# A change to a kernel

A Trainium2 kernel in Tile for eight cores. Each change is traced through the code before it is run; then its result is given, and at the end why.

## The inputs

From the reference program:

~~~python
kernel_name = 'mk_seq_postln_d1_jaxref_r4_b77ff8'
~~~

The reference program's inputs, by name, type and shape, before any split over the cores:

~~~text
L0_attn_x: bfloat16 [4, 1024, 256]
L0_attn_W_in: bfloat16 [256, 1160]
L0_attn_conv_w: bfloat16 [640, 4]
L0_attn_conv_b: bfloat16 [640]
L0_attn_dt_bias: bfloat16 [8]
L0_attn_A_log: bfloat16 [8]
L0_attn_D: bfloat16 [8]
L0_attn_norm_w: bfloat16 [512]
L0_attn_W_out: bfloat16 [512, 256]
L0_ffn_sg: bfloat16 [704, 256]
L0_ffn_su: bfloat16 [704, 256]
L0_ffn_sd: bfloat16 [256, 704]
L0_ffn_rg: bfloat16 [7, 704, 256]
L0_ffn_ru: bfloat16 [7, 704, 256]
L0_ffn_rd: bfloat16 [7, 256, 704]
L0_ffn_wr: bfloat16 [7, 256]
L0_ffn_rb: bfloat16 [7]
~~~

## The kernel

This version passes the check below. Parts that the changes do not touch are left out, as marked.

~~~python
import contextlib
import concourse.bass as bass
import concourse.tile as tile
from concourse import mybir
from concourse.dve_ops import TENSOR_MUL_SAT
from concourse.replica_groups import PhysicalAddress, get_dma_mask_from_physical, logical_to_physical_core_id
F32 = mybir.dt.float32
BF = mybir.dt.bfloat16
I32 = mybir.dt.int32
U32 = mybir.dt.uint32
ACT = mybir.ActivationFunctionType
ALU = mybir.AluOpType
GROUPS = [list(range(8))]
def input_shard_spec():
    return {}
def kernel(tc, ins, outs):
    nc = tc.nc
    V, S, G, T, SP = nc.vector, nc.scalar, nc.gpsimd, nc.tensor, nc.sync
    out = outs[0]
    x_d = ins["L0_attn_x"][:, :, :].flatten_outer_dims()
    with tc.sbuf_pool(name="glob", bufs=1) as gp, tc.psum_pool(name="ps", bufs=1) as pp, contextlib.ExitStack() as stack:
        mstack = contextlib.ExitStack()
        cp = mstack.enter_context(tc.sbuf_pool(name="const", bufs=1))
        bp = mstack.enter_context(tc.sbuf_pool(name="big", bufs=1))
        wp = mstack.enter_context(tc.sbuf_pool(name="work", bufs=2))
        def mm_ps(shape=(128, 512), dt=F32, name="mm"):
            return pp.tile(list(shape), dt, name=name, tag="mm", bufs=4)
        def tp_ps(shape=(128, 512), dt=BF, name="tp"):
            return pp.tile(list(shape), dt, name=name, tag="tp", bufs=2)
        def d_ps(shape=(128, 1024), dt=F32, name="dps"):
            return pp.tile(list(shape), dt, name=name, tag="d", bufs=1)
        mhalf = gp.tile([128, 1], F32, name="mhalf")
        def rsq(dst, src):
            t = wp.tile([128, 1], F32, name="rsqt")
            G.tensor_scalar(out=t[:], in0=src, scalar1=1e-5, scalar2=None, op0=ALU.add)
            G.tensor_tensor(out=dst[:], in0=t[:], in1=mhalf[:], op=ALU.pow)
        ET = mybir.EngineType
        stack.enter_context(contextlib.nullcontext())
        ordered = contextlib.ExitStack()
        ordered.enter_context(tc.manual_schedule(engines={ET.PE, ET.Activation, ET.DVE, ET.Pool}))
        idb = gp.tile([128, 128], BF, name="idb")
        G.memset(idb[:], 1.0)
        G.affine_select(out=idb[:], in_=idb[:], pattern=[[-1, 128]], base=0, channel_multiplier=1, compare_op=ALU.is_equal, fill=0.0)
        cbr = cp.tile([128, 640], BF, name="cbr")
        V.memset(cbr[:], 0.0)
        S.preload_act_table_set("natural_log_exp_and_others")
        pid_sp = SP.partition_id()
        cw = cp.tile([128, 5, 4], BF, name="cw")
        S.dma_start(out=cw[:], in_=ins["L0_attn_conv_w"][:, :].rearrange("(t p) k -> p t k", p=128))
        W = bp.tile([128, 2, 1160], BF, name="W")
        Win = ins["L0_attn_W_in"][:, :].rearrange("(k p) n -> p k n", p=128)
        S.dma_start(out=W[:, :, 512:1160], in_=Win[:, :, 512:1160])
        dtb8 = cp.tile([128, 8], BF, name="dtb8")
        S.dma_start(out=dtb8[:], in_=ins["L0_attn_dt_bias"][:].partition_broadcast(128))
        xt = bp.tile([128, 4, 256], BF, name="xt")
        SP.dma_start(out=xt[:], in_=x_d[bass.ds(pid_sp * 512, 512), :].rearrange("(c p) d -> p c d", p=128))
        hal = cp.tile([3, 256], BF, name="hal")
        hb = (pid_sp // 2) * 1024 + (pid_sp % 2) * 509
        SP.dma_start(out=hal[:], in_=x_d[bass.ds(hb, 3), :])
        pidi = cp.tile([128, 1], U32, name="pidi")
        SP.dma_start(out=pidi[:], in_=nc.partition_id_tensor[:, :].partition_broadcast(128))
        alog = cp.tile([128, 8], BF, name="alog")
        SP.dma_start(out=alog[:], in_=ins["L0_attn_A_log"][:].partition_broadcast(128))
        SP.dma_start(out=cbr[0:1, :], in_=ins["L0_attn_conv_b"][:].unsqueeze(0))
        D8 = cp.tile([128, 8], BF, name="D8")
        SP.dma_start(out=D8[:], in_=ins["L0_attn_D"][:].partition_broadcast(128))
        egu = [gp.tile([128, 8, 1408], BF, name=f"egu{k}") for k in range(2)]
        edn = gp.tile([128, 8, 1536], BF, name="edn")
        hall = gp.tile([128, 8, 256], BF, name="hall")
        SP.dma_start(out=W[:, :, 0:512], in_=Win[:, :, 0:512])
        nas = [bp.tile([128, 2, 1536], BF, name=f"na{i}") for i in range(3)]
# ... lines 72 to 74 left out
        shared = [ins[k] for k in ("L0_ffn_sg", "L0_ffn_su", "L0_ffn_sd")]
        def own_load(i, a, dst, part):
            if i == 2:
                SP.dma_start(out=dst.rearrange("p (k i) -> p k i", k=2)[:, :, 0:704], in_=a.rearrange("(k p) i -> p k i", p=128))
            elif part == 0:
                SP.dma_start(out=dst.rearrange("p (t h) -> p t h", t=6)[:, 0:5, :], in_=a[0:640, :].rearrange("(t p) h -> p t h", p=128))
            else:
                SP.dma_start(out=dst.rearrange("p (t h) -> p t h", t=6)[0:64, 5, :], in_=a[640:704, :])
        order = [(0, 0), (1, 0), (0, 1), (1, 1), (2, 0)]
        for i, part in order:
            own_load(i, shared[i], nas[i][:, 0, :], part)
        for i, part in order:
            own_load(i, routed[i], nas[i][:, bass.ds(d7, 1), :].squeeze(1), part)
        ga, ua = (nas[i][:, 0, :].rearrange("p (t h) -> p t h", t=6) for i in range(2))
        da = nas[2][:, 0, :].rearrange("p (k i) -> p k i", k=2)
        Wo = bp.tile([128, 4, 256], BF, name="Wo")
        SP.dma_start(out=Wo[:], in_=ins["L0_attn_W_out"][:, :].rearrange("(k p) n -> p k n", p=128))
        nw = cp.tile([128, 4], BF, name="nw")
        SP.dma_start(out=nw[:], in_=ins["L0_attn_norm_w"][:].rearrange("(k p) -> p k", p=128))
        V.memset(mhalf[:], -0.5)
        onesb = gp.tile([128, 128], BF, name="onesb")
        V.memset(onesb[:], 1.0)
        rb8 = gp.tile([128, 8], BF, name="rb8")
        V.memset(rb8[:], -1e30)
        SP.dma_start(out=rb8[:, 0:7], in_=ins["L0_ffn_rb"][:].partition_broadcast(128))
        wr = gp.tile([128, 256], BF, name="wr")
        V.memset(wr[:], 0.0)
        SP.dma_start(out=wr[0:7, :], in_=ins["L0_ffn_wr"][:, :])
        pio = cp.tile([128, 1], I32, name="pio")
        G.iota(pio[:], pattern=[[0, 1]], base=0, channel_multiplier=1)
        iof = gp.tile([128, 8], F32, name="iof")
        G.iota(iof[:], pattern=[[1, 8]], base=0, channel_multiplier=0, allow_small_or_imprecise_dtypes=True)
        hio3 = cp.tile([128, 8, 128], BF, name="hio")
        hio = hio3[:]
        G.iota(hio, pattern=[[1, 8], [0, 128]], base=0, channel_multiplier=0, allow_small_or_imprecise_dtypes=True)
        mgu = [gp.tile([128, 11, 128], BF, name=f"mgu{k}") for k in range(2)]
        mdn = gp.tile([128, 6, 256], BF, name="mdn")
        G.memset(mdn[64:128, 5, :], 0.0)
        idf = cp.tile([128, 128], F32, name="idf")
        G.tensor_copy(out=idf[:], in_=idb[:])
        e127 = cp.tile([128, 128], F32, name="e127")
        G.memset(e127[:], 1.0)
        G.affine_select(out=e127[:], in_=e127[:], pattern=[[0, 128]], base=-127, channel_multiplier=1, compare_op=ALU.is_equal, fill=0.0)
        maskt = cp.tile([128, 4, 128], BF, name="maskt")
        G.memset(maskt[:], 0.0)
        G.affine_select(out=maskt[:], in_=maskt[:], pattern=[[0, 4], [1, 128]], base=0, channel_multiplier=-1, compare_op=ALU.is_ge, fill=-1e38)
        pb = cp.tile([128, 7], I32, name="pb")
        sh_and = dict(op0=ALU.arith_shift_right, op1=ALU.bitwise_and)
        V.tensor_scalar(out=pb[:, 0:1], in0=pio[:], scalar1=7, scalar2=None, op0=ALU.bitwise_and)
        V.tensor_scalar(out=pb[:, 1:2], in0=pio[:], scalar1=3, scalar2=3, **sh_and)
        V.tensor_scalar(out=pb[:, 2:3], in0=pio[:], scalar1=5, scalar2=None, op0=ALU.arith_shift_right)
        V.tensor_scalar(out=pb[:, 3:4], in0=pio[:], scalar1=3, scalar2=None, op0=ALU.bitwise_and)
        V.tensor_scalar(out=pb[:, 4:5], in0=pio[:], scalar1=3, scalar2=1, **sh_and)
        V.tensor_scalar(out=pb[:, 5:6], in0=pio[:], scalar1=4, scalar2=1, **sh_and)
        V.tensor_scalar(out=pb[:, 6:7], in0=pio[:], scalar1=2, scalar2=1, **sh_and)
        pf = cp.tile([128, 7], F32, name="pf")
        V.tensor_copy(out=pf[:], in_=pb[:])
        mO, m23 = pf[:, 4:5], pf[:, 5:6]
        pinv = cp.tile([128, 2], F32, name="pinv")
        V.tensor_scalar(out=pinv[:], in0=pf[:, 4:6], scalar1=-1.0, scalar2=1.0, op0=ALU.mult, op1=ALU.add)
        mE, m01 = pinv[:, 0:1], pinv[:, 1:2]
        qs = cp.tile([128, 2], F32, name="qs")
        V.scalar_tensor_tensor(out=qs[:, 0:1], in0=pf[:, 2:3], scalar=2.0, in1=pf[:, 6:7], op0=ALU.mult, op1=ALU.add)
        V.scalar_tensor_tensor(out=qs[:, 1:2], in0=pf[:, 1:2], scalar=-100.0, in1=qs[:, 0:1], op0=ALU.mult, op1=ALU.add)
        m4 = cp.tile([128, 4], F32, name="m4")
        chm = cp.tile([128, 4], F32, name="chm")
        chA = cp.tile([128, 4], F32, name="chA")
        chB = cp.tile([128, 4], F32, name="chB")
        V.tensor_scalar(out=m4[:], in0=iof[:, 0:4], scalar1=pf[:, 3:4], scalar2=None, op0=ALU.is_equal)
        V.tensor_scalar(out=chm[:], in0=iof[:, 0:4], scalar1=pf[:, 2:3], scalar2=None, op0=ALU.is_equal)
        V.tensor_scalar(out=chA[:], in0=chm[:], scalar1=m23, scalar2=-1.0, op0=ALU.mult, op1=ALU.mult)
        V.tensor_scalar(out=chB[:], in0=chm[:], scalar1=m01, scalar2=None, op0=ALU.mult)
        d8 = cp.tile([128, 8], F32, name="d8")
        V.tensor_scalar(out=d8[:], in0=iof[:], scalar1=pf[:, 0:1], scalar2=None, op0=ALU.is_equal)
        xT = bp.tile([128, 2, 516], BF, name="xT")
# ... lines 150 to 152 left out
        cwf = cp.tile([128, 5, 4], F32, name="cwf")
        V.tensor_copy(out=cwf[:], in_=cw[:])
        dg = bp.tile([128, 5, 4, 128], BF, name="dg")
        def diag(ts, eng):
            for t in ts:
                for k in range(4):
                    if eng is S:
                        S.activation(out=dg[:, t, k, :], in_=idb[:], func=ACT.Copy, scale=cwf[:, t, k:k + 1])
                    else:
                        eng.tensor_scalar(out=dg[:, t, k, :], in0=idb[:], scalar1=cwf[:, t, k:k + 1], scalar2=None, op0=ALU.mult)
# ... lines 163 to 165 left out
        Wdt = cp.tile([128, 2, 4, 8], BF, name="Wdt")
        for kt in range(2):
            V.tensor_copy(out=Wdt[:, kt], in_=W[:, kt, 1152:1160].unsqueeze(1).to_broadcast([128, 4, 8]))
        for kt in range(2):
# ... lines 170 to 177 left out
        t8 = cp.tile([128, 8], F32, name="t8")
        dtb = cp.tile([128, 1], F32, name="dtb")
        V.tensor_tensor(out=t8[:], in0=d8[:], in1=dtb8[:], op=ALU.mult)
        V.reduce_sum(out=dtb[:], in_=t8[:], axis=mybir.AxisListType.X)
        pidh = cp.tile([128, 1], I32, name="pidh")
        half = cp.tile([128, 1], F32, name="half")
        hm = cp.tile([3, 256], BF, name="hm")
        ph = tp_ps(shape=(128, 2, 4), name="htp")
        V.tensor_scalar(out=pidh[:], in0=pidi[:].bitcast(I32), scalar1=1, scalar2=None, op0=ALU.bitwise_and)
        V.tensor_copy(out=half[:], in_=pidh[:])
        V.tensor_scalar(out=hm[:], in0=hal[:], scalar1=half[0:3, :], scalar2=None, op0=ALU.mult)
        def ct(name, dt=F32):
            return cp.tile([128, 128], dt, name=name)
        Xc = bp.tile([128, 5, 516], BF, name="Xc")
        def inproj_ch(t):
            px = mm_ps(name="pxc")
            for kt in range(2):
                T.matmul(px[:], lhsT=W[:, kt, 512 + 128 * t:640 + 128 * t], rhs=xT[:, kt, 3:515], start=(kt == 0), stop=(kt == 1))
            if t not in (2, 3):
                S.activation(out=Xc[:, t, 3:515], in_=px[:], func=ACT.Copy)
            return px
        av = ct("av")
        S.activation(out=av[:], in_=pdt[:], func=ACT.Abs, bias=dtb[:])
        vp = ct("vp")
        V.tensor_scalar(out=vp[:], in0=pdt[:], scalar1=dtb[:], scalar2=0.0, op0=ALU.add, op1=ALU.max)
        ee = ct("ee")
        S.activation(out=ee[:], in_=av[:], func=ACT.Exp, scale=-1.0)
        lnw = ct("lnw")
        S.activation(out=lnw[:], in_=ee[:], func=ACT.Ln, bias=1.0)
        t8b = cp.tile([128, 8], F32, name="t8b")
        alg = cp.tile([128, 1], F32, name="alg")
        V.tensor_tensor(out=t8b[:], in0=d8[:], in1=alog[:], op=ALU.mult)
        V.reduce_sum(out=alg[:], in_=t8b[:], axis=mybir.AxisListType.X)
        eA = cp.tile([128, 1], F32, name="eA")
        S.activation(out=eA[:], in_=alg[:], func=ACT.Exp)
        inproj_ch(4)
        inproj_ch(0)
        for kt in range(2):
            T.transpose(ph[:, kt, 0:3], hm[:, kt * 128:(kt + 1) * 128], idb[0:3, 0:3])
        V.tensor_copy(out=xT[:, :, 0:3], in_=ph[:, :, 0:3])
# ... lines 218 to 224 left out
        ue = ct("ue")
        V.tensor_scalar(out=ue[:], in0=ee[:], scalar1=-0.5, scalar2=1.0, op0=ALU.mult, op1=ALU.add)
        V.tensor_mul(out=ue[:], in0=ue[:], in1=ee[:])
        V.tensor_max(out=ue[:], in0=ue[:], in1=lnw[:])
        dt = ct("dt")
        V.tensor_add(out=dt[:], in0=ue[:], in1=vp[:])
        cum = ct("cum")
        V.tensor_tensor_scan(out=cum[:], data0=dt[:], data1=vp[:], initial=0.0, op0=ALU.add, op1=ALU.max)
        negA = cp.tile([128, 1], F32, name="negA")
        V.tensor_scalar(out=negA[:], in0=eA[:], scalar1=-1.0, scalar2=None, op0=ALU.mult)
        cend = cp.tile([128, 1], F32, name="cend")
        V.tensor_scalar(out=cend[:], in0=cum[:, 127:128], scalar1=negA[:], scalar2=None, op0=ALU.mult)
        ec = ct("ec")
        S.activation(out=ec[:], in_=cum[:], func=ACT.Exp, scale=negA[:])
        dec = ct("dec")
        S.activation(out=dec[:], in_=cum[:], func=ACT.Exp, scale=eA[:], bias=cend[:])
        S.preload_act_table_set("silu_and_others")
        V.tensor_copy(out=Xc[:, :, 0:3], in_=phx[:, :, 0:3])
        V.tensor_copy(out=Xc[:, 2, 3:515], in_=pxc2[:])
        V.tensor_copy(out=Xc[:, 3, 3:515], in_=pxc3[:])
        rm = cp.tile([128, 4], F32, name="rm")
        V.tensor_scalar(out=rm[:], in0=iof[:, 0:4], scalar1=pf[:, 1:2], scalar2=None, op0=ALU.is_equal)
        t4 = ct("t4")
        V.tensor_scalar(out=t4[:], in0=dt[:], scalar1=rm[:, 1:2], scalar2=None, op0=ALU.mult)
        V.scalar_tensor_tensor(out=t4[:], in0=ec[:], scalar=rm[:, 0:1], in1=t4[:], op0=ALU.mult, op1=ALU.add)
        V.tensor_mul(out=dec[:], in0=dec[:], in1=dt[:])
        V.scalar_tensor_tensor(out=t4[:], in0=dec[:], scalar=rm[:, 2:3], in1=t4[:], op0=ALU.mult, op1=ALU.add)
        tm = cp.tile([128, 4, 4, 8], F32, name="tm")
        cd = cp.tile([128, 4, 4], F32, name="cd")
        cpd = cp.tile([128, 4, 4], F32, name="cpd")
        def wtrans(dst, blocks, eng):
            ps = mm_ps(shape=(128, 1024), dt=BF, name="wtp")
            off = 0
            np_ = 128
            for (a, n) in blocks:
                kk, mp = a.shape[0], a.shape[1]
                np_ = min(np_, mp)
                T.transpose(ps[0:mp, off:off + n], a, idb[0:kk, 0:kk])
                off += n
            if eng is S:
                S.activation(out=dst, in_=ps[0:np_, 0:off], func=ACT.Copy)
            else:
                V.tensor_copy(out=dst, in_=ps[0:np_, 0:off])
        def wtrans_gu(kt, e0, e1):
            hs = slice(kt * 128, kt * 128 + 128)
            wtrans(mgu[kt][:, 0:8, :].rearrange("p a b -> p (a b)"), [(w[:, j, hs], 128) for j in range(4) for w in (ga, ua)], e0)
            wtrans(mgu[kt][:, 8:11, :].rearrange("p a b -> p (a b)"), [(w[:, 4, hs], 128) for w in (ga, ua)] + [(w[0:64, 5, hs], 64) for w in (ga, ua)], e1)
        def wtrans_dn():
            wtrans(mdn[:, 0:4, :].rearrange("p a b -> p (a b)"), [(da[:, k, i * 128:(i + 1) * 128], 128) for i in range(4) for k in (0, 1)], V)
            wtrans(mdn[:, 4, :], [(da[:, k, 512:640], 128) for k in (0, 1)], V)
            wtrans(mdn[0:64, 5, :], [(da[:, k, 640:704], 128) for k in (0, 1)], V)
        zs = bp.tile([128, 4, 512], BF, name="zs")
        xs = bp.tile([128, 4, 512], BF, name="xs")
        pc4 = bp.tile([128, 4, 4, 128], BF, name="pc4")
        bcs, cT, gsb, bT = pc4[:, 0], pc4[:, 1], pc4[:, 2], pc4[0:64, 3]
        xdt = bp.tile([128, 4, 512], BF, name="xdt")
        xw = bp.tile([128, 4, 512], BF, name="xw")
        hl = bp.tile([128, 4, 256], F32, name="hl")
        hbuf = bp.tile([128, 256], BF, name="hbuf")
        cTs = bp.tile([128, 4, 4, 128], BF, name="cTs")
        Mt = bp.tile([128, 4, 8, 128], BF, name="Mt")
        Ms = [Mt[:, c] for c in range(4)]
        def conv(c, mid=None):
            pbc = tp_ps(shape=(128, 128), dt=F32, name="pbc")
            T.matmul(pbc[:], lhsT=onesb[:], rhs=cbr[:, 512:640], start=True, stop=False)
            for k in range(4):
                T.matmul(pbc[:], lhsT=Xc[:, 4, 128 * c + k:128 * c + k + 128], rhs=dg[:, 4, k, :], start=False, stop=(k == 3))
            px = mm_ps(name="px")
            T.matmul(px[:], lhsT=onesb[:], rhs=cbr[:, 0:512], start=True, stop=False, skip_group_check=True)
            for t in range(4):
                if t == 2 and mid:
                    mid()
                for k in range(4):
                    T.matmul(px[:, 128 * t:128 * t + 128], lhsT=Xc[:, t, 128 * c + k:128 * c + k + 128], rhs=dg[:, t, k, :], start=False, stop=(k == 3), skip_group_check=True)
            S.activation(out=bcs[:, c, :], in_=pbc[:], func=ACT.Silu)
            S.activation(out=xs[:, c, :], in_=px[:], func=ACT.Silu)
        def zproj(c):
            pz = mm_ps(name="pz")
            for kt in range(2):
                T.matmul(pz[:], lhsT=xT[:, kt, 3 + 128 * c:131 + 128 * c], rhs=W[:, kt, 0:512], start=(kt == 0), stop=(kt == 1))
            S.activation(out=zs[:, c, :], in_=pz[:], func=ACT.Silu)
        def decay(c):
            halves = [d_ps()] if c % 2 == 0 else [mm_ps(name="dm0"), mm_ps(name="dm1")]
            for hh in range(2):
                o = halves[0][:, hh * 512:hh * 512 + 512] if c % 2 == 0 else halves[hh][:]
                T.matmul(o, lhsT=lhc[:, c, :], rhs=rhD[:, 4 * hh:4 * hh + 4, :].rearrange("p a b -> p (a b)"), start=True, stop=False)
                T.matmul(o, lhsT=idb[:], rhs=maskt[:].rearrange("p a b -> p (a b)"), start=False, stop=True)
            for i, t in enumerate(halves):
                w = 1024 // len(halves)
                S.activation(out=Ms[c].rearrange("p h t -> p (h t)")[:, i * w:(i + 1) * w], in_=t[:], func=ACT.Exp)
        def mulM(c):
            V.tensor_tensor(out=Ms[c], in0=Ms[c], in1=gsb[:, c, :].unsqueeze(1).to_broadcast([128, 8, 128]), op=ALU.mult)
        def post1(c):
            pb_ = tp_ps(shape=(128, 128), name="bctp")
            T.transpose(pb_[:], bcs[:, c, :], idb[:])
            V.tensor_copy(out=bT[:, c, :], in_=pb_[0:64, :])
            V.tensor_copy(out=cT[0:64, c, :], in_=pb_[64:128, :])
            V.tensor_copy(out=cT[64:128, c, :], in_=pb_[64:128, :])
        def state(c):
            pst = mm_ps(shape=(128, 256), name="pst")
            T.matmul(pst[0:64, :], lhsT=bcs[:, c, 0:64], rhs=xw[:, c, 0:256], start=True, stop=True)
            T.matmul(pst[64:128, :], lhsT=bcs[:, c, 0:64], rhs=xw[:, c, 256:512], start=True, stop=True)
            if c == 0:
                V.tensor_copy(out=hl[:, 1, :], in_=pst[:])
            else:
                hv = wp.tile([128, 256], F32, name="hv")
                V.tensor_tensor(out=hv[:].rearrange("p (h d) -> p h d", h=4), in0=hl[:, c, :].rearrange("p (h d) -> p h d", h=4), in1=cd[:, c, :].unsqueeze(2).to_broadcast([128, 4, 64]), op=ALU.mult)
                V.tensor_tensor(out=(hl[:, c + 1, :] if c < 3 else hbuf[:]), in0=hv[:], in1=pst[:], op=ALU.add)
        def scores(c):
            pg = tp_ps(shape=(128, 128), dt=F32, name="pg")
            T.matmul(pg[:], lhsT=bT[:, c, :], rhs=cT[0:64, c, :], start=True, stop=True)
            V.tensor_copy(out=gsb[:, c, :], in_=pg[:])
        def scaled_c(c):
            pe_ = mm_ps(name="pec")
            T.matmul(pe_[:], lhsT=selE[:, 2 * c:2 * c + 2, :].rearrange("p a b -> p (a b)"), rhs=ecd[:].rearrange("p a b -> p (a b)"), start=True, stop=True)
            V.tensor_tensor(out=cTs[:, c], in0=pe_[:].rearrange("p (h t) -> p h t", h=4), in1=cT[:, c, :].unsqueeze(1).to_broadcast([128, 4, 128]), op=ALU.mult)
        def xwt(c):
            G.tensor_tensor(out=xw[:, c, :].rearrange("p (h d) -> p h d", h=8), in0=xs[:, c, :].rearrange("p (h d) -> p h d", h=8), in1=tm[:, c, 2, :].unsqueeze(2).to_broadcast([128, 8, 64]), op=ALU.mult)
        hcs = xT[:].rearrange("p k n -> p (k n)")[:, 0:1024].rearrange("p (c n) -> p c n", c=4)
        def hstart(c):
            if c == 0:
                V.tensor_scalar(out=hcs[:, 0, :], in0=hall[:, bass.ds((pid_v // 2) * 2, 1), :].squeeze(1), scalar1=half[:], scalar2=None, op0=ALU.mult)
                return
            hv2 = wp.tile([128, 256], F32, name="hv")
            eng = V if c == 1 else G
            eng.tensor_tensor(out=hv2[:].rearrange("p (h d) -> p h d", h=4), in0=hcs[:, 0, :].rearrange("p (h d) -> p h d", h=4), in1=cpd[:, c, :].unsqueeze(2).to_broadcast([128, 4, 64]), op=ALU.mult)
            eng.tensor_tensor(out=hcs[:, c, :], in0=hv2[:], in1=hl[:, c, :], op=ALU.add)
        def wt1():
            wtrans_gu(1, S, S)
            return cc.remote_dma_broadcast_einops(egu[1][:], mgu[1][:].rearrange("p a b -> p (a b)"), remote_sem=cc.sems[1], **bc)
        def wt2():
            return cc.remote_dma_broadcast_einops(edn[:], mdn[:].rearrange("p a b -> p (a b)"), remote_sem=cc.sems[2], **bc)
        ecd = cp.tile([128, 4, 128], BF, name="ecd")
        selE = cp.tile([128, 8, 64], BF, name="selE")
        delta = cp.tile([128, 8, 128], BF, name="delta")
        rhD = delta
        lhc = cp.tile([128, 4, 128], BF, name="lhc")
        hi, lo, pc, vr = (ct(n, BF) for n in ("hi", "lo", "pc", "vr"))
        dd_ = cp.tile([128, 8, 128], BF, name="ddiag")
        nwf = cp.tile([128, 4], F32, name="nwf")
        Wos = Wo
        G.tensor_scalar(out=delta[:], in0=hio, scalar1=pf[:, 0:1], scalar2=None, op0=ALU.is_equal)
        G.tensor_tensor(out=dd_[:], in0=idb[:].unsqueeze(1).to_broadcast([128, 8, 128]), in1=D8[:].unsqueeze(2).to_broadcast([128, 8, 128]), op=ALU.mult)
# ... lines 368 to 370 left out
        def xdtt(c):
            G.tensor_tensor(out=xdt[:, c, :].rearrange("p (h d) -> p h d", h=8), in0=xs[:, c, :].rearrange("p (h d) -> p h d", h=8), in1=tm[:, c, 1, :].unsqueeze(2).to_broadcast([128, 8, 64]), op=ALU.mult)
        def tmT():
            ptm = mm_ps(shape=(128, 128), name="ptm")
            T.transpose(ptm[:], t4[:], idf[:])
            V.tensor_copy(out=tm[:].rearrange("p c r h -> p (c r h)"), in_=ptm[:])
# ... lines 377 to 379 left out
        V.tensor_scalar(out=hi[:], in0=cum[:], scalar1=negA[:], scalar2=None, op0=ALU.mult)
        V.scalar_tensor_tensor(out=lo[:], in0=cum[:], scalar=negA[:], in1=hi[:], op0=ALU.mult, op1=ALU.subtract)
        V.tensor_scalar(out=pc[:], in0=hi[:], scalar1=mE, scalar2=None, op0=ALU.mult)
        V.scalar_tensor_tensor(out=pc[:], in0=lo[:], scalar=mO, in1=pc[:], op0=ALU.mult, op1=ALU.add)
        V.tensor_scalar(out=vr[:], in0=pc[:], scalar1=m01, scalar2=m23, op0=ALU.mult, op1=ALU.add)
        V.tensor_tensor(out=rhD[:], in0=delta[:], in1=vr[:].unsqueeze(1).to_broadcast([128, 8, 128]), op=ALU.mult)
# ... lines 386 to 392 left out
        V.tensor_copy(out=cd[0:64], in_=pcd3[0:64, :, 0:4])
        V.tensor_copy(out=cd[64:128], in_=pcd3[64:128, :, 4:8])
        for c in range(4):
            V.tensor_scalar(out=lhc[:, c, :], in0=pc[:], scalar1=chA[:, c:c + 1], scalar2=chB[:, c:c + 1], op0=ALU.mult, op1=ALU.add)
        pid_v = V.partition_id()
        V.tensor_copy(out=cpd[:, 1, :], in_=cd[:, 0, :])
        V.tensor_mul(out=cpd[:, 2, :], in0=cpd[:, 1, :], in1=cd[:, 1, :])
        V.tensor_mul(out=cpd[:, 3, :], in0=cpd[:, 2, :], in1=cd[:, 2, :])
        V.tensor_scalar(out=selE[:], in0=hio[:, :, 0:64], scalar1=qs[:, 1:2], scalar2=None, op0=ALU.is_equal)
        xwt(2)
        conv(3)
# ... lines 404 to 413 left out
        zproj(3)
        S.preload_act_table_set("natural_log_exp_and_others")
        state(3)
        n2 = cc.remote_dma_broadcast_einops(hall[:], hbuf[:], remote_sem=cc.sems[3], **bc)
# ... lines 418 to 423 left out
        G.tensor_tensor(out=Wos[:], in0=Wo[:], in1=nw[:].unsqueeze(2).to_broadcast([128, 4, 256]), op=ALU.mult)
# ... lines 425 to 430 left out
        mulM(0)
        post1(2)
        post1(3)
        decay(2)
        scores(2)
        scaled_c(2)
        decay(3)
        mulM(1)
        hstart(0)
        scores(3)
        scaled_c(3)
        n4 = wt1()
        S.preload_act_table_set("silu_and_others")
        x1f = gp.tile([128, 4, 256], F32, name="x1f")
        x1b = gp.tile([128, 4, 256], BF, name="x1b")
        x1l = W[:].rearrange("p k n -> p (k n)")[:, 1024:2048].rearrange("p (c n) -> p c n", c=4)
        x1T = gp.tile([128, 2, 512], BF, name="x1T")
        x1lT = W[:].rearrange("p k n -> p (k n)")[:, 0:1024].rearrange("p (k n) -> p k n", k=2)
        yzs = [None] * 4
        pys = [None] * 4
        rss = [None] * 4
        yTs = [None] * 4
        def y_a(c):
            pt = None
            if c % 2 == 1:
                pt = d_ps(shape=(128, 2, 512), name="py")
                ptv = [pt[:, hh, 0:256] for hh in range(2)]
            else:
                ptv = [mm_ps(shape=(128, 256), name=f"pyh{hh}")[:] for hh in range(2)]
            for hh in range(2):
                for n, (l, r) in enumerate(((dd_, xs), (Ms[c], xdt))):
                    for h4 in range(4):
                        h = 4 * hh + h4
                        T.matmul(ptv[hh][:, h4 * 64:h4 * 64 + 64], lhsT=l[:, h, :], rhs=r[:, c, h * 64:h * 64 + 64], start=(n == 0 and h4 == 0), stop=False, skip_group_check=True)
            for h4 in range(4):
                for hh in range(2):
                    T.matmul(ptv[hh][:, h4 * 64:h4 * 64 + 64], lhsT=cTs[64 * hh:64 * hh + 64, c, h4, :], rhs=hcs[64 * hh:64 * hh + 64, c, h4 * 64:h4 * 64 + 64], start=False, stop=True, skip_group_check=True)
            pys[c] = (pt, ptv)
        def y_z(c):
            pt, ptv = pys[c]
            yz = yzs[c] = wp.tile([128, 512], BF, name="yz")
            if c % 2 == 1:
                V.tensor_tensor(out=yz[:].rearrange("p (a b) -> p a b", a=2), in0=pt[:, :, 0:256], in1=zs[:, c, :].rearrange("p (a b) -> p a b", a=2), op=ALU.mult)
            else:
                for hh in range(2):
                    V.tensor_tensor(out=yz[:, hh * 256:hh * 256 + 256], in0=ptv[hh], in1=zs[:, c, hh * 256:hh * 256 + 256], op=ALU.mult)
        def y_b(c):
            yz = yzs[c]
            ss = wp.tile([128, 1], F32, name="ss")
            sq = wp.tile([128, 512], BF, name="sq", bufs=1)
            pyt = tp_ps(shape=(128, 4, 128), name="pyt")
            for k in range(4):
                T.transpose(pyt[:, k, :], yz[:, k * 128:(k + 1) * 128], idb[:])
            yT = yTs[c] = wp.tile([128, 4, 128], BF, name="yT")
            S.activation(out=yT[:], in_=pyt[:], func=ACT.Copy)
            S.activation(out=sq[:], in_=yz[:], func=ACT.Square, scale=512.0 ** -0.5, accum_out=ss[:])
            rss[c] = wp.tile([128, 1], F32, name="rs")
            rsq(rss[c], ss[:])
        def y_c(c):
            po = mm_ps(shape=(128, 256), name="po")
            for k in range(4):
                T.matmul(po[:], lhsT=yTs[c][:, k, :], rhs=Wos[:, k, :], start=(k == 0), stop=(k == 3))
            r1 = wp.tile([128, 256], F32, name="r1")
            V.scalar_tensor_tensor(out=r1[:], in0=po[:], scalar=rss[c][:], in1=xt[:, c, :], op0=ALU.mult, op1=ALU.add)
            bs = wp.tile([128, 6], F32, name="bs")
            V.bn_stats(out=bs[:], in_=r1[:])
            mv = wp.tile([128, 2], F32, name="mv")
            V.bn_aggr(out=mv[:], in_=bs[:])
            rstd = wp.tile([128, 1], F32, name="rstd")
            rsq(rstd, mv[:, 1:2])
            return r1, mv, rstd
        def y_d(c, r1, mv, rstd):
            V.tensor_scalar(out=x1f[:, c, :], in0=r1[:], scalar1=mv[:, 0:1], scalar2=rstd[:], op0=ALU.subtract, op1=ALU.mult)
            eng = G if c < 3 else V
            if c < 3:
                S.activation(out=x1b[:, c, :], in_=x1f[:, c, :], func=ACT.Copy)
            else:
                V.tensor_copy(out=x1b[:, c, :], in_=x1f[:, c, :])
            eng.tensor_tensor(out=x1l[:, c, :], in0=x1f[:, c, :], in1=x1b[:, c, :], op=ALU.subtract)
        def y_e(c):
            ps = tp_ps(shape=(128, 4, 128), name="x1tp")
            for n, src in enumerate((x1b, x1l)):
                for kt in range(2):
                    T.transpose(ps[:, 2 * n + kt, :], src[:, c, kt * 128:(kt + 1) * 128], idb[:])
            for n, dst in enumerate((x1T, x1lT)):
                if c < 3:
                    S.activation(out=dst[:, :, c * 128:(c + 1) * 128], in_=ps[:, 2 * n:2 * n + 2, :], func=ACT.Copy)
                else:
                    V.tensor_copy(out=dst[:, :, c * 128:(c + 1) * 128], in_=ps[:, 2 * n:2 * n + 2, :])
        wrT = gp.tile([128, 2, 8], BF, name="wrT")
        def wr_t():
            ps = tp_ps(shape=(128, 2, 128), name="wrtp")
            for kt in range(2):
                T.transpose(ps[:, kt, :], wr[:, kt * 128:(kt + 1) * 128], idb[:])
            V.tensor_copy(out=wrT[:], in_=ps[:, :, 0:8])
        lg = gp.tile([128, 4, 8], F32, name="lg")
        mx = gp.tile([128, 4, 8], F32, name="mx")
        mi = gp.tile([128, 4, 8], U32, name="mi")
        def top2(c):
            pl = tp_ps(shape=(128, 8), dt=F32, name="pl")
            for n, src in enumerate((x1T, x1lT)):
                for kt in range(2):
                    T.matmul(pl[:], lhsT=src[:, kt, c * 128:(c + 1) * 128], rhs=wrT[:, kt, :], start=(n == 0 and kt == 0), stop=(n == 1 and kt == 1))
            V.tensor_tensor(out=lg[:, c, :], in0=pl[:], in1=rb8[:], op=ALU.add)
            V.max(out=mx[:, c, :], in_=lg[:, c, :])
            V.max_index(out=mi[:, c, :], in_max=mx[:, c, :], in_values=lg[:, c, :])
        def fill(n):
            wf = mm_ps(name="fill")
            for _ in range(n):
                T.matmul(wf[:].rearrange("p (a b) -> p a b", a=4), lhsT=idb[:], rhs=idb[:].unsqueeze(1).to_broadcast([128, 4, 128]), start=True, stop=True)
        hstart(1)
        hstart(2)
# ... lines 543 to 546 left out
        y_a(1)
        y_z(1)
        y_b(0)
        y_a(2)
        mulM(3)
        y_z(2)
        y_b(1)
        ln0 = y_c(0)
        y_a(3)
        y_z(3)
        y_b(2)
        ln1 = y_c(1)
        y_d(0, *ln0)
        y_b(3)
        ln2 = y_c(2)
        wtrans_dn()
        y_d(1, *ln1)
        wr_t()
        y_e(0)
        ln3 = y_c(3)
        y_d(2, *ln2)
        n1 = wt2()
        fill(3)
        y_e(1)
        fill(2)
        y_d(3, *ln3)
        top2(0)
        y_e(2)
        fill(2)
        top2(1)
        top2(2)
        y_e(3)
        fill(2)
        top2(3)
        tri = gp.tile([128, 128], BF, name="tri")
        G.memset(tri[:], 1.0)
        G.affine_select(out=tri[:], in_=tri[:], pattern=[[1, 128]], base=0, channel_multiplier=-1, compare_op=ALU.is_gt, fill=0.0)
        z8 = gp.tile([128, 8], F32, name="z8")
        G.memset(z8[:], 0.0)
        io16 = gp.tile([128, 1024], mybir.dt.float16, name="io16")
        G.iota(io16[:], pattern=[[1, 1024]], base=0, channel_multiplier=0, allow_small_or_imprecise_dtypes=True)
        mstack.close()
        ep = stack.enter_context(tc.sbuf_pool(name="moe", bufs=1))
        wp = stack.enter_context(tc.sbuf_pool(name="work2", bufs=2))
        cc.wait_inc(cc.sems[0], n0, acquire=[egu[0][:]])
        cc.wait_inc(cc.sems[1], n4, acquire=[egu[1][:]])
        hTe = [ep.tile([128, 6, 512], BF, name=f"hTe{i}") for i in range(2)]
        for i in range(2):
            G.memset(hTe[i][64:128, 5, :], 0.0)
        ys = [[ep.tile([128, 512], BF, name=f"ys{i}{kt}") for kt in range(2)] for i in range(2)]
# ... lines 597 to 599 left out
        oall = ep.tile([128, 8, 1024], BF, name="oall")
# ... lines 601 to 608 left out
        hT = ep.tile([128, 6, 512], BF, name="hT")
        wg = gu[7]
        Xe = ep.tile([128, 7, 2, 512], BF, name="Xe")
        Pes = {}
        def shared_gu(j):
# ... lines 614 to 616 left out
            sg = wp.tile([128, 512], BF, name="sgs")
            if j < 5:
                put = mm_ps(name="put")
                for kt in range(2):
                    T.matmul(put[:], lhsT=wg[kt][:, 2 * j + 1, :], rhs=x1T[:, kt, :], start=(kt == 0), stop=(kt == 1))
                S.activation(out=sg[:], in_=pgt[:], func=ACT.Silu)
                return lambda: V.tensor_tensor(out=hT[:, j, :], in0=sg[:], in1=put[:], op=ALU.mult)
            S.activation(out=sg[0:64, :], in_=pgt[0:64, :], func=ACT.Silu)
            return lambda: V.tensor_tensor(out=hT[0:64, 5, :], in0=sg[0:64, :], in1=pgt[64:128, :], op=ALU.mult)
        def counts(e):
            eng_ = V
            r = nc.values_load(cI[0:1, e:e + 1], engines=[ET.PE, ET.Activation, ET.DVE] + ([ET.Pool] if eng_ is G else []), min_val=1, max_val=512, skip_runtime_bounds_check_because="a token count of 512 rows, floored at one")
            for eng in (T, S, V) + ((G,) if eng_ is G else ()):
                eng.move_shape([eng.shape_register(e)], [[(1, r)]])
            Pe = Pes[e] = wp.tile([128, 4, 512], BF, name="Pe", bufs=3)
            rv = eng_.shape_register(e)
            for c in range(4):
                eng_.tensor_scalar(out=Pe[:, c, :].shape_from_register(rv), in0=io16[:, 0:512].shape_from_register(rv), scalar1=rke[:, c, e:e + 1], scalar2=None, op0=ALU.is_equal)
        def gather(e, kts=(0, 1)):
            Pe, rt, rs_ = Pes[e], T.shape_register(e), S.shape_register(e)
            for kt in kts:
                px = tp_ps(dt=F32, name="px")
                for c in range(4):
                    T.matmul(px[:].shape_from_register(rt), lhsT=x1b[:, c, kt * 128:(kt + 1) * 128], rhs=Pe[:, c, :].shape_from_register(rt), start=(c == 0), stop=(c == 3))
                S.activation(out=Xe[:, e, kt, :].shape_from_register(rs_), in_=px[:].shape_from_register(rs_), func=ACT.Copy)
        B48 = [128, 4, 8]
        mif = ep.tile([128, 4, 2], F32, name="mif")
        V.tensor_copy(out=mif[:], in_=mi[:, :, 0:2])
        ohs = []
        for k in range(2):
            oh = ep.tile([128, 4, 8], F32, name=f"oh{k}")
            V.tensor_tensor(out=oh[:], in0=iof[:].unsqueeze(1).to_broadcast(B48), in1=mif[:, :, k:k + 1].to_broadcast(B48), op=ALU.is_equal)
            ohs.append(oh)
        mb = ep.tile([128, 4, 8], BF, name="mb")
        V.tensor_tensor(out=mb[:], in0=ohs[0][:], in1=ohs[1][:], op=ALU.add)
# ... lines 652 to 657 left out
        rk = ep.tile([128, 5, 8], F32, name="rk")
        V.tensor_copy(out=rk[:], in_=pr[:])
        cI = ep.tile([1, 8], I32, name="cI")
        cO = ep.tile([1, 8], I32, name="cO")
        V.tensor_scalar(out=cI[:], in0=rk[0:1, 4, :], scalar1=1.0, scalar2=None, op0=ALU.max)
        rke = ep.tile([128, 4, 8], F32, name="rke")
        V.scalar_tensor_tensor(out=rke[:], in0=rk[:, 0:4, :], scalar=1.0, in1=mb[:], op0=ALU.add, op1=ALU.mult)
        V.tensor_scalar(out=rke[:], in0=rke[:], scalar1=-1.0, scalar2=None, op0=ALU.add)
# ... lines 666 to 669 left out
        incl = ep.tile([128, 8], F32, name="incl")
        V.tensor_tensor_scan(out=incl[:], data0=rk[:, 4, :], data1=z8[:], initial=0.0, op0=ALU.add, op1=ALU.add)
        offs = ep.tile([128, 8], F32, name="offs")
        V.tensor_tensor(out=offs[:], in0=incl[:], in1=rk[:, 4, :], op=ALU.subtract)
        V.tensor_copy(out=cO[:], in_=offs[0:1, :])
# ... lines 675 to 680 left out
        st = ep.tile([128, 4, 8], F32, name="st")
        th = ep.tile([128, 4], F32, name="th")
        sk = [ep.tile([128, 4, 8], F32, name=f"sk{k}") for k in range(2)]
        slot = [ep.tile([128, 4], F32, name=f"slot{k}") for k in range(2)]
        wk2 = [ep.tile([128, 4], F32, name=f"wk{k}") for k in range(2)]
        Pk = [ep.tile([128, 4, 1024], BF, name=f"P{k}") for k in range(2)]
        PT = ep.tile([128, 8, 512], BF, name="PT")
        def slots():
            V.tensor_tensor(out=st[:], in0=rk[:, 0:4, :], in1=offs[:].unsqueeze(1).to_broadcast(B48), op=ALU.add)
            V.tensor_tensor(out=th[:].unsqueeze(2), in0=mx[:, :, 0:1], in1=mx[:, :, 1:2], op=ALU.subtract)
            S.activation(out=th[:], in_=th[:], func=ACT.Tanh, scale=0.5)
            for k in range(2):
                V.tensor_tensor(out=sk[k][:], in0=st[:], in1=ohs[k][:], op=ALU.mult)
                V.reduce_sum(out=slot[k][:], in_=sk[k][:], axis=mybir.AxisListType.X)
                V.tensor_scalar(out=wk2[k][:], in0=th[:], scalar1=(0.5, -0.5)[k], scalar2=0.5, op0=ALU.mult, op1=ALU.add)
        def onehots(c):
            for k in range(2):
                V.tensor_scalar(out=Pk[k][:, c, :], in0=io16[:], scalar1=slot[k][:, c:c + 1], scalar2=wk2[k][:, c:c + 1], op0=ALU.is_equal, op1=ALU.mult)
            G.tensor_tensor(out=Pk[0][:, c, :], in0=Pk[0][:, c, :], in1=Pk[1][:, c, :], op=ALU.add)
        def combine(c):
            ps = tp_ps(shape=(128, 8, 128), name="ptp")
            for sl in range(8):
                T.transpose(ps[:, sl, :], Pk[0][:, c, sl * 128:sl * 128 + 128], idb[:])
            if c % 2:
                S.activation(out=PT[:, :, c * 128:(c + 1) * 128], in_=ps[:], func=ACT.Copy)
            else:
                V.tensor_copy(out=PT[:, :, c * 128:(c + 1) * 128], in_=ps[:])
        SW = 1536
        YT = [ep.tile([128, SW], BF, name=f"YT{kt}") for kt in range(2)]
        oreg = {}
        def pair(i):
            if i % 3 == 0:
                t = d_ps(name="bgu")
                return t[:, 0:512], t[:, 512:1024]
            return mm_ps(name="bg")[:], mm_ps(name="bu")[:]
        def gate_up(e, j):
            rt, rs_, rv = T.shape_register(e), S.shape_register(e), V.shape_register(e)
            h = hTe[e % 2]
            bg, bu = pair(e * 6 + j)
            for kt in range(2):
                T.matmul(bg.shape_from_register(rt), lhsT=gu[e][kt][:, 2 * j, :], rhs=Xe[:, e, kt, :].shape_from_register(rt), start=(kt == 0), stop=(kt == 1))
            if j < 5:
                for kt in range(2):
                    T.matmul(bu.shape_from_register(rt), lhsT=gu[e][kt][:, 2 * j + 1, :], rhs=Xe[:, e, kt, :].shape_from_register(rt), start=(kt == 0), stop=(kt == 1))
                up, rows = bu, slice(0, 128)
            else:
                up, rows = bg[64:128, :], slice(0, 64)
            sg = wp.tile([128, 512], BF, name="sgd", bufs=3)
            S.activation(out=sg[rows, :].shape_from_register(rs_), in_=bg[rows, :].shape_from_register(rs_), func=ACT.Silu)
            V.custom_op(TENSOR_MUL_SAT, out=h[rows, j, :].shape_from_register(rv), in0=sg[rows, :].shape_from_register(rv), in1=up.shape_from_register(rv), s0=3.0e38, s1=-3.0e38)
        def down(e, kt, eng):
            rt = T.shape_register(e)
            h = hTe[e % 2]
            if kt == 0:
                oreg[e] = nc.values_load(cO[0:1, e:e + 1], engines=[ET.DVE if e > 4 else ET.Pool], min_val=0, max_val=1024, skip_runtime_bounds_check_because="a running sum of 1024 slots")
            yd = tp_ps(dt=F32, name="yd")
            for j in range(6):
                T.matmul(yd[:].shape_from_register(rt), lhsT=dn[e][:, j, kt * 128:(kt + 1) * 128], rhs=h[:, j, :].shape_from_register(rt), start=(j == 0), stop=(j == 5))
            if e == 6:
                return yd
            copy_y(e, kt, eng, yd)
        def place_y(e, kt):
            (V if e > 4 else G).tensor_copy(out=YT[kt][:, bass.ds(oreg[e], 512)], in_=ys[e % 2][kt][:])
        def copy_y(e, kt, eng, yd, place=True):
            rs_, rv = S.shape_register(e), V.shape_register(e)
            yt = ys[e % 2][kt]
            if eng is S:
                S.activation(out=yt[:].shape_from_register(rs_), in_=yd[:].shape_from_register(rs_), func=ACT.Copy)
            else:
                V.tensor_copy(out=yt[:].shape_from_register(rv), in_=yd[:].shape_from_register(rv))
            if place:
                place_y(e, kt)
        Ys = ep.tile([128, 8, 256], BF, name="Ys")
        accs = [None] * 4
        def shared_down(c):
            accs[c] = mm_ps(shape=(128, 256), name="acc")
            for j in range(6):
                kk = 128 if j < 5 else 64
                T.matmul(accs[c][:], lhsT=hT[0:kk, j, c * 128:(c + 1) * 128], rhs=dn[7][0:kk, j, :], start=(j == 0), stop=False)
        def part(c, half):
            for sl in range(4 * half, 4 * half + 4):
                T.matmul(accs[c][:], lhsT=PT[:, sl, c * 128:(c + 1) * 128], rhs=Ys[:, sl, :], start=False, stop=(sl == 7))
        def unslot(half, engs, later=False):
            ps = d_ps(shape=(128, 2, 2, 2, 256), dt=BF, name="ytp")
            for q in range(2):
                for s2 in range(2):
                    for kt in range(2):
                        sl = 4 * half + 2 * q + s2
                        T.transpose(ps[:, q, 0, s2, kt * 128:kt * 128 + 128], YT[kt][:, sl * 128:sl * 128 + 128], idb[:])
            def copies():
                for q, eng in enumerate(engs):
                    o = Ys[:, 4 * half + 2 * q:4 * half + 2 * q + 2, :]
                    if eng is S:
                        S.activation(out=o, in_=ps[:, q, 0], func=ACT.Copy)
                    else:
                        V.tensor_copy(out=o, in_=ps[:, q, 0])
            if later:
                return copies
            copies()
        slots()
        for e in range(7):
            for j in range(6):
                gate_up(e, j)
                if j == 0 and e < 5:
                    gather(e + 2, (0,))
                if j == 1 and e > 0:
                    down(e - 1, 0, S)
                if j == 2 and e < 5:
                    gather(e + 2, (1,))
                if j == 3 and e > 0:
                    down(e - 1, 1, S)
                if j == 3 and e < 4:
                    counts(e + 3)
                if j == 4 and e < 3:
                    shared_gu(e + 3)()
                if j == 2 and e < 4:
                    onehots(e)
                if j == 5 and e >= 2 and e < 6:
                    combine(e - 2)
        shared_down(0)
        ucopy = unslot(0, (S, S), True)
        yd0 = down(6, 0, S)
        yd1 = down(6, 1, V)
        copy_y(6, 0, S, yd0, False)
        copy_y(6, 1, V, yd1, False)
        ucopy()
        place_y(6, 0)
        place_y(6, 1)
        shared_down(1)
        unslot(1, (V, S))
        part(0, 0)
        def to_rank0(slots_, src, sem, dst):
            for arm in tc.SwitchCoreId([ET.Pool, ET.SP], n=128):
                rank = arm.logical % 8
                phys = [logical_to_physical_core_id(arm.logical - rank + r) for r in range(8)]
                masks = [get_dma_mask_from_physical(p, phys[0]) for p in phys]
                if rank:
                    pa = PhysicalAddress.from_phys(phys[0])
                    cc.remote_dma(slots_[:, rank, :], src, remote_sem=sem, pid=pa.pnc, routing_id=pa.rid, dma_engine_mask=masks[rank])
                else:
                    cc.wait_inc(sem, sum(bin(m).count("1") for m in masks[1:]), acquire=[slots_])
                    SP.dma_start(out=dst, in_=slots_)
        ov = oall[:].rearrange("p r f -> p (r f)").rearrange("p (c r d) -> p c r d", c=4, r=8)
        def scatter(c):
# ... lines 825 to 830 left out
            r2 = wp.tile([128, 256], F32, name="r2")
            V.tensor_tensor(out=r2[:], in0=acc[:], in1=x1f[:, c, :], op=ALU.add)
            bs = wp.tile([128, 6], F32, name="bs")
            V.bn_stats(out=bs[:], in_=r2[:])
            mv = wp.tile([128, 2], F32, name="mv")
            V.bn_aggr(out=mv[:], in_=bs[:])
            rstd = wp.tile([128, 1], F32, name="rstd")
            rsq(rstd, mv[:, 1:2])
            return r2, mv, rstd
        def finish(c, r2, mv, rstd):
            V.tensor_scalar(out=ov[:, c, 0], in0=r2[:], scalar1=mv[:, 0:1], scalar2=rstd[:], op0=ALU.subtract, op1=ALU.mult)
            dst = out[:, :, :].flatten_outer_dims().rearrange("(r c p) d -> c p r d", r=8, p=128)[c]
            to_rank0(ov[:, c], ov[:, c, 0], so_[c], dst)
        ln = scatter(0)
        for c in range(1, 4):
# ... lines 846 to 851 left out
~~~

## The check

Each version is built for the chip and then run in the instruction-level simulator with its race detector on. The run must end, and the outputs must be finite and agree with the reference within bounds. A version can fail by a data race, a semaphore race, a deadlock, NaN or inf, wrong values, a read of memory that it has not written, or a refusal by the build. The simulator fills memory that was never written with NaN and refuses most reads of bytes that still belong to an earlier tile. Tile gives a tile its slot at its first write; tiles of one tag take their slots in the order in which the code first writes them, while other ready work may be reordered; a deadlock over slots is found when the kernel is built.

## Change 1, to the kernel above

~~~diff
--- before.py
+++ after.py
@@ -29,11 +29,11 @@
             return pp.tile(list(shape), dt, name=name, tag="tp", bufs=2)
         def d_ps(shape=(128, 1024), dt=F32, name="dps"):
             return pp.tile(list(shape), dt, name=name, tag="d", bufs=1)
-        mhalf = gp.tile([128, 1], F32, name="mhalf")
-        def rsq(dst, src):
+        epst = gp.tile([128, 1], F32, name="epst")
+        def rsq(dst, src, scale=1.0):
             t = wp.tile([128, 1], F32, name="rsqt")
-            G.tensor_scalar(out=t[:], in0=src, scalar1=1e-5, scalar2=None, op0=ALU.add)
-            G.tensor_tensor(out=dst[:], in0=t[:], in1=mhalf[:], op=ALU.pow)
+            S.activation(out=t[:], in_=src, func=ACT.Ln, bias=epst[:], scale=scale)
+            S.activation(out=dst[:], in_=t[:], func=ACT.Exp, scale=-0.5)
         ET = mybir.EngineType
         stack.enter_context(contextlib.nullcontext())
         ordered = contextlib.ExitStack()
@@ -91,7 +91,7 @@
         SP.dma_start(out=Wo[:], in_=ins["L0_attn_W_out"][:, :].rearrange("(k p) n -> p k n", p=128))
         nw = cp.tile([128, 4], BF, name="nw")
         SP.dma_start(out=nw[:], in_=ins["L0_attn_norm_w"][:].rearrange("(k p) -> p k", p=128))
-        V.memset(mhalf[:], -0.5)
+        V.memset(epst[:], 1e-5)
         onesb = gp.tile([128, 128], BF, name="onesb")
         V.memset(onesb[:], 1.0)
         rb8 = gp.tile([128, 8], BF, name="rb8")
@@ -270,9 +270,9 @@
             wtrans(mgu[kt][:, 0:8, :].rearrange("p a b -> p (a b)"), [(w[:, j, hs], 128) for j in range(4) for w in (ga, ua)], e0)
             wtrans(mgu[kt][:, 8:11, :].rearrange("p a b -> p (a b)"), [(w[:, 4, hs], 128) for w in (ga, ua)] + [(w[0:64, 5, hs], 64) for w in (ga, ua)], e1)
         def wtrans_dn():
-            wtrans(mdn[:, 0:4, :].rearrange("p a b -> p (a b)"), [(da[:, k, i * 128:(i + 1) * 128], 128) for i in range(4) for k in (0, 1)], V)
-            wtrans(mdn[:, 4, :], [(da[:, k, 512:640], 128) for k in (0, 1)], V)
-            wtrans(mdn[0:64, 5, :], [(da[:, k, 640:704], 128) for k in (0, 1)], V)
+            wtrans(mdn[:, 0:4, :].rearrange("p a b -> p (a b)"), [(da[:, k, i * 128:(i + 1) * 128], 128) for i in range(4) for k in (0, 1)], S)
+            wtrans(mdn[:, 4, :], [(da[:, k, 512:640], 128) for k in (0, 1)], S)
+            wtrans(mdn[0:64, 5, :], [(da[:, k, 640:704], 128) for k in (0, 1)], S)
         zs = bp.tile([128, 4, 512], BF, name="zs")
         xs = bp.tile([128, 4, 512], BF, name="xs")
         pc4 = bp.tile([128, 4, 4, 128], BF, name="pc4")
@@ -440,7 +440,6 @@
         scores(3)
         scaled_c(3)
         n4 = wt1()
-        S.preload_act_table_set("silu_and_others")
         x1f = gp.tile([128, 4, 256], F32, name="x1f")
         x1b = gp.tile([128, 4, 256], BF, name="x1b")
         x1l = W[:].rearrange("p k n -> p (k n)")[:, 1024:2048].rearrange("p (c n) -> p c n", c=4)
@@ -482,30 +481,27 @@
             for k in range(4):
                 T.transpose(pyt[:, k, :], yz[:, k * 128:(k + 1) * 128], idb[:])
             yT = yTs[c] = wp.tile([128, 4, 128], BF, name="yT")
+            S.activation(out=sq[:], in_=yz[:], func=ACT.Square, accum_out=ss[:])
             S.activation(out=yT[:], in_=pyt[:], func=ACT.Copy)
-            S.activation(out=sq[:], in_=yz[:], func=ACT.Square, scale=512.0 ** -0.5, accum_out=ss[:])
             rss[c] = wp.tile([128, 1], F32, name="rs")
-            rsq(rss[c], ss[:])
+            rsq(rss[c], ss[:], 1.0 / 512)
         def y_c(c):
             po = mm_ps(shape=(128, 256), name="po")
             for k in range(4):
                 T.matmul(po[:], lhsT=yTs[c][:, k, :], rhs=Wos[:, k, :], start=(k == 0), stop=(k == 3))
-            r1 = wp.tile([128, 256], F32, name="r1")
-            V.scalar_tensor_tensor(out=r1[:], in0=po[:], scalar=rss[c][:], in1=xt[:, c, :], op0=ALU.mult, op1=ALU.add)
-            bs = wp.tile([128, 6], F32, name="bs")
-            V.bn_stats(out=bs[:], in_=r1[:])
-            mv = wp.tile([128, 2], F32, name="mv")
+            r1 = x1f[:, c, :]
+            V.scalar_tensor_tensor(out=r1, in0=po[:], scalar=rss[c][:], in1=xt[:, c, :], op0=ALU.mult, op1=ALU.add)
+            bs = wp.tile([128, 6], F32, name="bs", bufs=4)
+            V.bn_stats(out=bs[:], in_=r1)
+            mv = wp.tile([128, 2], F32, name="mv", bufs=4)
             V.bn_aggr(out=mv[:], in_=bs[:])
-            rstd = wp.tile([128, 1], F32, name="rstd")
+            rstd = wp.tile([128, 1], F32, name="rstd", bufs=4)
             rsq(rstd, mv[:, 1:2])
             return r1, mv, rstd
         def y_d(c, r1, mv, rstd):
-            V.tensor_scalar(out=x1f[:, c, :], in0=r1[:], scalar1=mv[:, 0:1], scalar2=rstd[:], op0=ALU.subtract, op1=ALU.mult)
+            V.tensor_scalar(out=x1f[:, c, :], in0=r1, scalar1=mv[:, 0:1], scalar2=rstd[:], op0=ALU.subtract, op1=ALU.mult)
             eng = G if c < 3 else V
-            if c < 3:
-                S.activation(out=x1b[:, c, :], in_=x1f[:, c, :], func=ACT.Copy)
-            else:
-                V.tensor_copy(out=x1b[:, c, :], in_=x1f[:, c, :])
+            eng.tensor_copy(out=x1b[:, c, :], in_=x1f[:, c, :])
             eng.tensor_tensor(out=x1l[:, c, :], in0=x1f[:, c, :], in1=x1b[:, c, :], op=ALU.subtract)
         def y_e(c):
             ps = tp_ps(shape=(128, 4, 128), name="x1tp")
@@ -556,26 +552,26 @@
         y_z(3)
         y_b(2)
         ln1 = y_c(1)
-        y_d(0, *ln0)
         y_b(3)
         ln2 = y_c(2)
-        wtrans_dn()
+        y_d(0, *ln0)
+        ln3 = y_c(3)
+        S.preload_act_table_set("silu_and_others")
         y_d(1, *ln1)
         wr_t()
-        y_e(0)
-        ln3 = y_c(3)
+        wtrans_dn()
         y_d(2, *ln2)
         n1 = wt2()
-        fill(3)
+        y_e(0)
+        y_d(3, *ln3)
         y_e(1)
         fill(2)
-        y_d(3, *ln3)
         top2(0)
         y_e(2)
+        top2(1)
         fill(2)
-        top2(1)
+        y_e(3)
         top2(2)
-        y_e(3)
         fill(2)
         top2(3)
         tri = gp.tile([128, 128], BF, name="tri")
@@ -761,19 +757,19 @@
             for sl in range(4 * half, 4 * half + 4):
                 T.matmul(accs[c][:], lhsT=PT[:, sl, c * 128:(c + 1) * 128], rhs=Ys[:, sl, :], start=False, stop=(sl == 7))
         def unslot(half, engs, later=False):
-            ps = d_ps(shape=(128, 2, 2, 2, 256), dt=BF, name="ytp")
+            pss = [d_ps(shape=(128, 2, 256), dt=BF, name="ytp"), tp_ps(shape=(128, 2, 256), dt=BF, name="ytp2")]
             for q in range(2):
                 for s2 in range(2):
                     for kt in range(2):
                         sl = 4 * half + 2 * q + s2
-                        T.transpose(ps[:, q, 0, s2, kt * 128:kt * 128 + 128], YT[kt][:, sl * 128:sl * 128 + 128], idb[:])
+                        T.transpose(pss[q][:, s2, kt * 128:kt * 128 + 128], YT[kt][:, sl * 128:sl * 128 + 128], idb[:])
             def copies():
                 for q, eng in enumerate(engs):
                     o = Ys[:, 4 * half + 2 * q:4 * half + 2 * q + 2, :]
                     if eng is S:
-                        S.activation(out=o, in_=ps[:, q, 0], func=ACT.Copy)
+                        S.activation(out=o, in_=pss[q][:], func=ACT.Copy)
                     else:
-                        V.tensor_copy(out=o, in_=ps[:, q, 0])
+                        V.tensor_copy(out=o, in_=pss[q][:])
             if later:
                 return copies
             copies()
@@ -798,14 +794,15 @@
                 if j == 5 and e >= 2 and e < 6:
                     combine(e - 2)
         shared_down(0)
-        ucopy = unslot(0, (S, S), True)
+        ucopy = unslot(0, (V, V), True)
         yd0 = down(6, 0, S)
         yd1 = down(6, 1, V)
         copy_y(6, 0, S, yd0, False)
         copy_y(6, 1, V, yd1, False)
-        ucopy()
+        S.preload_act_table_set("natural_log_exp_and_others")
         place_y(6, 0)
         place_y(6, 1)
+        ucopy()
         shared_down(1)
         unslot(1, (V, S))
         part(0, 0)
~~~

### Trace

1. Hunks in order.
- `rsq`: two Pool ops (add, pow) become two ScalarE activations (Ln with `bias=epst[:]`, then Exp). `mhalf` becomes `epst`, pool `gp`.
- The memset now writes `epst` with 1e-5.
- `wtrans_dn`: the three PSUM copies move from V to S (tag "mm").
- The preload of the silu set after `wt1()` goes.
- `y_b`: Square precedes the yT copy and loses its scale; `rsq` gets 1/512.
- `y_c`/`y_d`: `r1` becomes `x1f[:, c, :]`; `bs`, `mv`, `rstd` get 4 buffers; the x1b copy for c<3 moves from S to G.
- The y calls are reordered and the silu preload placed after `y_c(3)`; one `fill(3)` goes.
- `unslot`: the single "d" tile becomes one "d" and one "tp" tile.
- Tail: `unslot(0, (V, V), True)`, a preload of the ln/exp set, `ucopy()` after both `place_y`.

2. `epst`. `V.memset(epst[:], 1e-5)` stands at the old memset's place, ahead of every `rsq` call, and writes all 128 partitions. No printed line still reads `mhalf`. The bias is an SBUF [128,1] fp32 operand, which ScalarE takes. `t` is written by Ln and read by Exp on one engine; issue order there is not completion, but Tile supplies the wait for a tracked read after write. No unwritten read here.

3. Numbers of `rsq`. Old: (src + 1e-5)^-0.5. New: exp(-0.5·ln(scale·src + 1e-5)). For `y_b` the old Square had scale 512^-0.5, hence ss = sum(yz²)/512; the new ss is sum(yz²) and Ln scales by 1/512. These are equal. For `mv[:, 1:2]` the scale is the default 1.0. The argument is at least about 1e-5, so Ln is finite. The Trainium skill puts exp within some hundred ULP, about 2e-5 relative; that is a per-token scale near the precision of the bf16 hi/lo split feeding the router. A near tie could move, but nothing printed makes that likely.

4. Activation sets. Could an activation run under the wrong set? The Trainium skill's ScalarE page says a function absent from the active set gives wrong results without a fault, and that the back end normally inserts the load. `natural_log_exp_and_others` is preloaded before `state(3)`; from there to `y_c(3)` the printed S functions are Copy, Exp, Square and Ln. No Silu is printed there, since `zproj(3)` precedes. Silu is preloaded before the shared and expert gate_up. Tanh in `slots()` is in the same position as before. The last Silu is in `gate_up(6, 5)`, ahead of the tail preload; after it come Copy and `scatter`'s Ln/Exp. The preloads fit.

5. `r1` in `x1f`. `y_c` writes `x1f[:, c, :]`, `bn_stats` reads it, `y_d` does `out=x1f[:, c, :], in0=r1`. Is the in-place op legal? Input and output are exactly the same fp32 bytes, and each port reads an element at the address it later writes; the hazard of the two-port mode concerns partial overlap. `po` is the only PSUM tensor input of the scalar_tensor_tensor. `x1f` has no writer between `y_c(c)` and `y_d(c)` on the same c. Good values.

6. Slots in the y phase. `mv` and `rstd` of c=0 live until `y_d(0)`, now after `y_c(2)`: three alive. ln3 is then the fourth, with `y_d(1)` and `y_d(2)` still owed. With 4 buffers each of c=0..3 has its own slot; two would have blocked, since ln2 would wait on `y_d(0)` behind it on V.
"rs" keeps 2: rs(2) needs rs(0), last read by V in `y_c(0)`, which precedes `y_b(2)`; rs(3) needs rs(1), read in `y_c(1)`, which precedes `y_b(3)`. "yT": yT(2) after the matmuls of `y_c(0)`, yT(3) after `y_c(1)`. "yz": yz(2) follows `y_b(0)`, yz(3) follows `y_b(1)`. `rsqt` is freed by the Exp that follows it. Every release precedes its need in the code order, so there is no cycle.

7. Reordered router. `y_e(0)` reads x1b and x1l of c=0, both written by G in `y_d(0)`. G's queue: `y_d(0)`, `y_d(1)`, `y_d(2)`, with the `n1` send following in the code. If that send waits on G, it needs mdn, copied by S after PE's `wtrans_dn`, which precedes `y_e(0)` on PE. No loop. `top2(2)` now follows `y_e(3)` but needs only column block 2, filled by `y_e(2)`; `top2(3)` comes after `y_e(3)`. `wrT` is written by `wr_t()` earlier. "tp" tiles x1tp and pl each have their reader printed right behind them.

8. `wtrans_dn` on S: PSUM bf16 reads into SBUF; the third call gives np_=64 and writes `mdn[0:64, 5, :]`, shape 64×256 on both sides. Legal. `wt2()` still follows.

9. `unslot` shapes and banks. [128,2,256] bf16 is 1024 bytes, one bank. PSUM is 4 mm + 2 tp + 2 banks of d = 8, unchanged. The transposes write even, unit-step runs of 128 bf16. The copies read `pss[q][:]` as [128,2,256], matching `Ys[:, 4*half+2*q : +2, :]`. All four blocks of each tile are written before the read.

10. Tail slots, the hard point. "tp" has 2 slots. First writes in order: ytp2 (in `unslot(0)`), yd0, yd1. ytp2 is released only by `ucopy()` on V, which comes after `copy_y(6, 1, V, yd1, False)` on V. Does yd1 need ytp2's slot? If the slots rotated strictly, yd1 would wait on ucopy, ucopy on the copy of yd1: a cycle. Tile, however, allocates from a pool of free slots: yd1 may take whichever is freed. yd0's reader is `copy_y(6, 0, S, yd0, False)` on S, which waits only on yd0's matmuls and work earlier in the code, on S and on G (`place_y(4, 0)` reads the same `ys` tile). It releases yd0's slot while PE stands at yd1. Then yd1's matmuls run, V copies yd1, then `place_y` twice, then ucopy frees ytp2 and the d tile. S has nothing between that depends on yd1. The cycle is not closed.

11. After it: `unslot(1)` needs the d slot (ucopy, earlier on V) and a tp slot (free by then). PE's `part(0, 0)` reads Ys[0:4], written by ucopy. The half-0 transposes read YT slots 0–511; expert 6 starts at 1024 minus its count, at least 512, so placing it later cannot be missed by half 0. Half 1 transposes wait for the `place_y` writes.

12. `scatter` is partly left out; its printed `rsq(rstd, mv[:, 1:2])` works from the work2 pool with `epst` in `gp`, still open. `bs`, `mv`, `rstd` there use another pool with its own counts.

13. Weighing: no fault is established. The riskiest new access is the third "tp" tile, yd1, while ytp2 is held; `copy_y(6, 0, S, yd0, False)` frees a slot ahead of it. Next is the accuracy of Ln/Exp for the router, which looks small. The forecast is a pass, with the remaining doubt on a deadlock if slots rotate.

Verdict before the run: it passes the check (chance of passing: 80 in 100).

### Result

The version passed the check.

## Why change 1 passed

A near version deadlocked:

~~~text
concourse.bass_interp.DeadlockException: Deadlock detected!
Tile r1_893 (needed by I-894, InstTensorScalarPtr from kernel.py::493) is waiting for a slot of tag 'r1' (without tag= or offset=, a tile's tag is its name) of pool 'work' (bufs=2); all of that tag's slots are held by r1_808, r1_864.
Tile wtp_943 (needed by I-944, InstMatmult from kernel.py::262) is waiting for a slot of tag 'mm' of pool 'ps' (bufs=4); all of that tag's slots are held by po_888, po_906, wtp_929, wtp_939.
If the tiles on a line above must be live at the same time, raise bufs= for their tag or give some of them another tag.
[cut]
~~~

From that version to this one:

~~~diff
--- before.py
+++ after.py
@@ -490,15 +490,15 @@
             for k in range(4):
                 T.matmul(po[:], lhsT=yTs[c][:, k, :], rhs=Wos[:, k, :], start=(k == 0), stop=(k == 3))
-            r1 = wp.tile([128, 256], F32, name="r1")
-            V.scalar_tensor_tensor(out=r1[:], in0=po[:], scalar=rss[c][:], in1=xt[:, c, :], op0=ALU.mult, op1=ALU.add)
-            bs = wp.tile([128, 6], F32, name="bs")
-            V.bn_stats(out=bs[:], in_=r1[:])
-            mv = wp.tile([128, 2], F32, name="mv")
+            r1 = x1f[:, c, :]
+            V.scalar_tensor_tensor(out=r1, in0=po[:], scalar=rss[c][:], in1=xt[:, c, :], op0=ALU.mult, op1=ALU.add)
+            bs = wp.tile([128, 6], F32, name="bs", bufs=4)
+            V.bn_stats(out=bs[:], in_=r1)
+            mv = wp.tile([128, 2], F32, name="mv", bufs=4)
             V.bn_aggr(out=mv[:], in_=bs[:])
-            rstd = wp.tile([128, 1], F32, name="rstd")
+            rstd = wp.tile([128, 1], F32, name="rstd", bufs=4)
             rsq(rstd, mv[:, 1:2])
             return r1, mv, rstd
         def y_d(c, r1, mv, rstd):
-            V.tensor_scalar(out=x1f[:, c, :], in0=r1[:], scalar1=mv[:, 0:1], scalar2=rstd[:], op0=ALU.subtract, op1=ALU.mult)
+            V.tensor_scalar(out=x1f[:, c, :], in0=r1, scalar1=mv[:, 0:1], scalar2=rstd[:], op0=ALU.subtract, op1=ALU.mult)
             eng = G if c < 3 else V
             eng.tensor_copy(out=x1b[:, c, :], in_=x1f[:, c, :])
@@ -774,4 +774,5 @@
                 return copies
             copies()
+        slots()
         for e in range(7):
             for j in range(6):
~~~

The order is now `y_c(0)`, `y_c(1)`, `y_c(2)`, `y_d(0)`, `y_c(3)`, `y_d(1)`. So the residual row of c=2 is first written while those of 0 and 1 still await `y_d`. With `r1 = wp.tile([128, 256], F32, name="r1")` in a pool of bufs=2, that third tile finds both slots held. V keeps its written order, so `y_d(0)`, which would free a slot, stands behind the blocked scalar_tensor_tensor.

The near version's message shows this: r1_893 waits for tag 'r1', held by r1_808 and r1_864, by the order in which the code makes them the tiles of c=2, 0 and 1. The 'mm' line is likely a consequence: po_888 and po_906 are held because V, their reader, is stopped; wtp_929 and wtp_939 because S, which copies them out, stands at the Ln of `y_c(2)`, which needs V's `bn_aggr`; the third tile of `wtrans_dn` then finds no slot. The diff's other line, `slots()`, comes after the y phase and has no part in the lines shown.

What keeps the version right is `r1 = x1f[:, c, :]`, a separate row for each c that takes no rotating slot, together with `bufs=4` on `mv`, which V also writes ahead of `y_d(0)` and which lives as long as r1 did. `rstd` lives as long, but S writes it, and a wait of S there would not keep V from `y_d(0)`; `bs` dies at `bn_aggr`. Two slots would do for those two. The in-place normalise in `y_d` reads and writes exactly the same elements. That strict issue order and two slots give the deadlock comes from the code and the message. The build finds it, so nothing reaches a chip.

The trace in hindsight. The forecast was right. Step 6 decided it: it counts three live statistics at `y_c(2)` and says two slots would block V ahead of `y_d(0)`; step 5 had moved r1 out of the pool. The near run shows that block on r1 itself. Step 6's "two would have blocked" holds for `mv` but not for `rstd`, whose writer is S: V would still reach `y_d(0)` and free the slot.

Step 11 holds: a count of at most 512 puts the start of expert 6 at 512 or later, and half 0 reads slots 0 to 511. It needs the counts to sum to 1024, which rests partly on the left-out routing lines.

Step 10 rested on reuse of any freed slot; the pass settles that `yd1` gets one. The pass also settles step 3's accuracy for the inputs run. Steps 4 and 12 rested partly on left-out lines.

To carry over. When normalisation calls are regrouped so that more producers run before the first consumer on an engine with fixed order, count the live tiles of every tag passed between them against its bufs, and check that each has enough slots or a row of its own.
